# A change to a kernel

A Trainium2 kernel in raw Bass. Each change is traced through the code before it is run; then its result is given, and at the end why.

## The inputs

From the reference program:

~~~python
kernel_name = 'mk_adj_ffn_d1_adj_r2_10da6a'
_drawn_inputs = setup_inputs
def setup_inputs(seed: int=0):
    np.random.seed(seed)
    _w = jnp.asarray
    def _rec_inputs():
        import jax
        import jax.numpy as jnp
        _gk = jax.random.key(seed)
        x = -0.0002928 + 1 * jax.random.normal(jax.random.fold_in(_gk, 1), (128, 64, 128), jnp.float32)
        _a = jax.random.bernoulli(jax.random.fold_in(_gk, 2), 0.125, (64, 64))
        _a = jnp.logical_or(_a, jnp.swapaxes(_a, -1, -2))
        _a = jnp.logical_or(_a, jnp.eye(64, dtype=bool))
        adj = _a.astype(jnp.int32)
        return (x, adj)
    x, adj = _rec_inputs()
    def _L0_gnn_setup():
        import jax, jax.numpy as jnp
        import numpy as np
        ALPHA = 0.2
        key = jax.random.key(seed)
        k1, k2, k3, k4 = jax.random.split(key, 4)
        B, N, Din, Dout = (8, 1024, 128, 128)
        h = jax.random.normal(k1, (B, N, Din), dtype=jnp.float32)
        adj = jax.random.randint(k2, (N, N), 0, 2, dtype=jnp.int32)
        w_bound = float(np.sqrt(6.0 / (Din + Dout)))
        a_bound = float(np.sqrt(6.0 / (2 * Dout + 1)))
        W = jax.random.uniform(k3, (Din, Dout), dtype=jnp.float32, minval=-w_bound, maxval=w_bound)
        a = jax.random.uniform(k4, (2 * Dout, 1), dtype=jnp.float32, minval=-a_bound, maxval=a_bound)
        return {'h': h, 'adj': adj, 'W': W, 'a': a}
    _L0_gnn_all = _L0_gnn_setup()
    _L0_gnn_in = {k: v for k, v in _L0_gnn_all.items() if k in ('W', 'a')}
    del _L0_gnn_all
    def _L0_ffn_setup():
        import jax, jax.numpy as jnp
        import numpy as np
        B, S, D, H, E, K = (8, 4096, 128, 512, 8, 2)
        key = jax.random.key(seed)
        ks = jax.random.split(key, 7)
        s_in = 1.0 / np.sqrt(D)
        s_hid = 1.0 / np.sqrt(H)
        return {'x': jax.random.normal(ks[0], (B, S, D), dtype=jnp.float32), 'Wg': jax.random.uniform(ks[1], (E, D), jnp.float32, -s_in, s_in), 'bg': jax.random.uniform(ks[2], (E,), jnp.float32, -s_in, s_in), 'W1': jax.random.uniform(ks[3], (E, H, D), jnp.float32, -s_in, s_in), 'b1': jax.random.uniform(ks[4], (E, H), jnp.float32, -s_in, s_in), 'W2': jax.random.uniform(ks[5], (E, D, H), jnp.float32, -s_hid, s_hid), 'b2': jax.random.uniform(ks[6], (E, D), jnp.float32, -s_hid, s_hid)}
    _L0_ffn_all = _L0_ffn_setup()
    _L0_ffn_in = {k: v for k, v in _L0_ffn_all.items() if k in ('Wg', 'bg', 'W1', 'b1', 'W2', 'b2')}
    del _L0_ffn_all
    return {'x': x, 'adj': adj, 'L0_gnn_W': _L0_gnn_in['W'], 'L0_gnn_a': _L0_gnn_in['a'], 'L0_ffn_Wg': _L0_ffn_in['Wg'], 'L0_ffn_bg': _L0_ffn_in['bg'], 'L0_ffn_W1': _L0_ffn_in['W1'], 'L0_ffn_b1': _L0_ffn_in['b1'], 'L0_ffn_W2': _L0_ffn_in['W2'], 'L0_ffn_b2': _L0_ffn_in['b2']}
def setup_inputs(seed=0):
    import zlib
    import numpy as np
    out = dict(_drawn_inputs(seed))
    spreads = {}
    factors = {'L0_ffn_b1': 4.006, 'L0_ffn_b2': 3.186}
    for name, (base, spread) in spreads.items():
        noise = np.random.default_rng([zlib.crc32(name.encode()), seed]).standard_normal(out[name].shape)
        drawn = base * np.exp(spread * noise) if base else spread * noise
        out[name] = jnp.asarray(drawn.astype(out[name].dtype))
    for name, factor in factors.items():
        out[name] = (out[name] * factor).astype(out[name].dtype)
    return out
~~~

## The kernel

This version passes the check below. Parts that the changes do not touch are left out, as marked.

~~~python
import concourse.bass as bass
from concourse import mybir
from contextlib import ExitStack
F32 = mybir.dt.float32
F32R = mybir.dt.float32r
BF16 = mybir.dt.bfloat16
I32 = mybir.dt.int32
U32 = mybir.dt.uint32
ALU = mybir.AluOpType
ACT = mybir.ActivationFunctionType
AX = mybir.AxisListType.X
P = 128
NODES = 64
TOKENS = 128 * NODES
D = 128
H = 512
E = 8
SUB = 4
GROUP = SUB * P
GROUPS = TOKENS // GROUP
HC = H // P
WEIGHT, ID = D, D + 1
ROW = D + 2
CAP = TOKENS + GROUP
EPS = 1e-5
SLOPE = 0.2
BATCHES = [slice(0, 1), slice(1, 4), slice(4, 8), slice(8, 12), slice(12, GROUPS)]
BATCH = 4
FULL = TOKENS // GROUP
BUFS = 4
QUADS = 7
STAGES = 5
MASKED = -1e30
META = 4
FIRST = 1
C_IDENT = 0
C_BEFORE = C_IDENT + P
C_EXPERT = C_BEFORE + P
C_BASE = C_EXPERT + 2 * SUB * E
C_TOKEN = C_BASE + SUB * E
C_PAD = C_TOKEN + 2 * SUB
C_FULL = C_PAD + SUB
C_END = C_FULL + FULL
def shape_constants(np):
    c = np.zeros((P, C_END), np.float32)
    c[:, C_IDENT:C_IDENT + P] = np.eye(P)
    c[:, C_BEFORE:C_BEFORE + P] = np.triu(np.ones((P, P)), 1)
    c[:, C_EXPERT:C_BASE] = np.tile(np.arange(E), 2 * SUB)
    c[:, C_BASE:C_TOKEN] = np.tile(np.arange(E) * CAP, SUB)
    for k in range(2):
        c[:, C_TOKEN + k * SUB:C_TOKEN + (k + 1) * SUB] = (np.arange(P)[:, None] * SUB + np.arange(SUB)[None, :]
                                                           + k * TOKENS - GROUP)
    c[:, C_PAD:C_FULL] = 2 * TOKENS + np.arange(P)[:, None] * SUB + np.arange(SUB)[None, :]
    c[:, C_FULL:C_END] = GROUP * (np.arange(FULL) + 1)
    return c
def gnn_moe_kernel(nc, x, adj, w, wt, a, wg_t, bg, w1_t, b1_t, w2_t, b2_t, consts, out):
    ctx = ExitStack()
    with ctx:
        def sb(name, shape, dt=F32):
            return ctx.enter_context(nc.sbuf_tensor(name, shape, dt))
        def sem(name):
            return ctx.enter_context(nc.semaphore(name))
        slots = nc.dram_tensor("expert_slots", [E * CAP, ROW], F32, kind="Internal").ap()
        moe_rows = nc.dram_tensor("moe_rows", [2 * TOKENS + GROUP, D], F32, kind="Internal").ap()
        moe_groups = moe_rows[0:2 * TOKENS, :].rearrange("(k g p s) d -> k g p (s d)", k=2, s=SUB, p=P)
        x_groups = x.rearrange("(g s p) d -> g p s d", s=SUB, p=P)
        out_groups = out.rearrange("(g s p) d -> g p s d", s=SUB, p=P)
        cst = sb("cst", [P, C_END])
        ident = cst[:, C_IDENT:C_IDENT + P]
        expert_no = cst[:, C_EXPERT:C_BASE].rearrange("p (k s e) -> p k s e", k=2, s=SUB)
        ident_b = sb("ident_b", [P, P], BF16)
        before_b = sb("before_b", [P, P], BF16)
        ones_b = sb("ones_b", [P, P], BF16)
        minus_half = sb("minus_half", [P, BATCH, SUB])
        act_scratch = sb("act_scratch", [P, 1])
        pool_scratch = sb("pool_scratch", [P, 1])
        w_sb = sb("w_sb", [P, D])
        wt_sb = sb("wt_sb", [P, D])
        a_sb = sb("a_sb", [P, 2])
        a_rep = sb("a_rep", [P, 2, P])
        w_a = sb("w_a", [P, 2, P])
        adj_i = sb("adj_i", [P, P], I32)
        mask_b = sb("mask_b", [P, SUB, P], BF16)
        wg_sb = sb("wg_sb", [P, E])
        bg_sb = sb("bg_sb", [P, E])
        b1_sb = sb("b1_sb", [P, E, HC])
# ... lines 87 to 92 left out
        w2_lo = sb("w2_lo", [P, E, HC, D], F32R)
        pad_rows = sb("pad_rows", [P, SUB, ROW])
        x_all = sb("x_all", [P, GROUPS, SUB, D])
        bn1 = sb("bn1", [P, BATCH, SUB, 6])
        mv1 = sb("mv1", [P, GROUPS, SUB, 2])
        var1 = sb("var1", [P, GROUPS, SUB])
        rstd1 = sb("rstd1", [P, GROUPS, SUB])
        bn2 = sb("bn2", [P, SUB, 6])
        mv2 = sb("mv2", [P, SUB, 2])
        var2 = sb("var2", [P, SUB])
        rstd2 = sb("rstd2", [P, SUB])
        shift = sb("shift", [P, SUB])
        xn1 = sb("xn1", [P, SUB, D])
        xn1_t = sb("xn1_t", [P, GROUP])
        z = sb("z", [P, SUB, P])
        wh = sb("wh", [P, SUB, D])
        score = sb("score", [P, SUB, P])
        smax = sb("smax", [P, SUB])
        neg_max = sb("neg_max", [P, SUB])
        prob = sb("prob", [P, SUB, P])
        psum_row = sb("psum_row", [P, SUB])
        prob_t = sb("prob_t", [P, SUB, P])
        inv_sum = sb("inv_sum", [P, SUB])
        hrelu = sb("hrelu", [P, SUB, D])
        hexp = sb("hexp", [P, SUB, D])
# ... lines 118 to 161 left out
        def moe_in(k, g):
            first, second = ((w1_raw, w2_raw), (w1_hi, w2_hi))[k]
            if g < E:
                return first[:, g, :].bitcast(F32)
            return second[:, g - E, :, :].bitcast(F32).rearrange("p c d -> p (c d)")
        bank = [ctx.enter_context(nc.psum_tensor(f"bank{n}", [P, 512], F32)) for n in range(8)]
# ... lines 168 to 188 left out
        wa_ok = sem("wa_ok")
        mask_ok = sem("mask_ok")
        pads_ok = sem("pads_ok")
        hi_ok = sem("hi_ok")
        lo_ok = sem("lo_ok")
        stats1_ok = sem("stats1_ok")
        stats2_ok = sem("stats2_ok")
        aggr1_ok = sem("aggr1_ok")
        aggr2_ok = sem("aggr2_ok")
        var1_ok = sem("var1_ok")
        var2_ok = sem("var2_ok")
        rstd1_ok = sem("rstd1_ok")
        rstd2_ok = sem("rstd2_ok")
        shift_ok = sem("shift_ok")
        xn1_ok = sem("xn1_ok")
        xn1_ps = sem("xn1_ps")
        xn1_t_ok = sem("xn1_t_ok")
        z_ps = sem("z_ps")
        wh_ps = sem("wh_ps")
        z_ok = sem("z_ok")
        wh_ok = sem("wh_ok")
        score_ok = sem("score_ok")
        max_ok = sem("max_ok")
        neg_ok = sem("neg_ok")
        exp_ok = sem("exp_ok")
# ... lines 214 to 221 left out
        x2_ok = sem("x2_ok")
        xn2_ok = sem("xn2_ok")
        xn2_ps = sem("xn2_ps")
        xn2_t_ok = sem("xn2_t_ok")
# ... lines 226 to 275 left out
        def tiles(ap):
            return ap[:, :].rearrange("p (t j) -> p t j", t=SUB)
        def later(n):
            return not isinstance(n, int) or n > 0
        def by_steps(eng, step):
            def at(t):
                step(t, [t - n if 0 <= t - n < GROUPS else None for n in range(STAGES)], t % 2, t // 2)
            for t in range(6):
                at(t)
            with eng.Fori(3, GROUPS // 2) as m:
                for q in range(2):
                    step(2 * m + q, [2 * m + (q - n) for n in range(STAGES)], q, m)
            for t in range(GROUPS, GROUPS + STAGES - 1):
                at(t)
        def block_bounds(eng):
            eng.wait_ge(table_ok, 1)
            return [0] + [eng.value_load(until_i[0:1, e:e + 1], min_val=1, max_val=TOKENS * 2 // GROUP + E)
                          for e in range(E)]
        def pairs_and_rest(eng):
            eng.wait_ge(table_ok, 1)
            return [eng.value_load(until_i[0:1, E + n:E + n + 1], min_val=1, max_val=most) for n, most in ((0, E), (1, 2))]
        def all_sent(eng, pairs, rest):
            for b in range(2):
                eng.wait_ge(scattered[b], pairs * (16 * SUB) + 16 * SUB * QUADS)
            eng.wait_ge(scattered[2], rest * (16 * SUB) + 16 * SUB * QUADS)
            eng.wait_ge(scattered[3], 16 * SUB * (QUADS + 1))
        block = ctx.enter_context(nc.Block())
        @block.sync
        def _(sp):
# ... lines 305 to 324 left out
            def pass_on(m, q):
                g = 2 * m + q
                xn2_due, sent, passed = [v if isinstance(v, int) else nc.snap(v) for v in
                                         (SUB * g + SUB, 16 * 2 * SUB * m, 32 * g)]
                sp.wait_ge(xn2_ok, xn2_due)
                if later(m):
                    sp.wait_ge(rows_out[q], sent)
                if later(g):
                    sp.wait_ge(rowx_ok, passed)
                for k in range(2):
                    sp.dma_start(rows[q][:, k, :, 0:D], xn2[q][:, :, :]).then_inc(rowx_ok, 16)
# ... lines 336 to 346 left out
            def load_block(first_row, i):
                sp.wait_ge(xs_ps, i + FIRST)
                sp.wait_ge(meta_ok, i + FIRST)
                sp.dma_start(xs[:, :, :], slots[bass.ds(first_row, GROUP), :].rearrange("(p s) r -> p s r", s=SUB)
                             ).then_inc(xs_in, 16)
# ... lines 352 to 375 left out
                sp.dma_start(moe_in(0, g), moe_groups[0, g]).then_inc(moe_got[g], 16)
            all_sent(sp, pairs, rest)
            sp.sem_inc(due_met, 1)
            for g in range(GROUPS):
                sp.dma_start(moe_in(1, g), moe_groups[1, g]).then_inc(moe_got1[g], 16)
            for g in range(GROUPS):
                sp.wait_ge(final_ok, g + 1)
                sp.dma_start(out_groups[g], x_all[:, g, :, :]).then_inc(out_ok, 16)
            sp.wait_ge(out_ok, 16 * GROUPS)
        @block.gpsimd
        def _(pool):
            nc.gpsimd.memset(adj_i[:, :], 0).then_inc(int_zeros, 1)
            nc.gpsimd.memset(minus_half[:, :, :], -0.5)
            nc.gpsimd.memset(pad_rows[:, :, :], 0.0).then_inc(row_zeros, 1)
            pool.wait_ge(c_cst, 16)
            pool.wait_ge(row_zeros, 1)
            nc.gpsimd.tensor_copy(pad_rows[:, :, ID].bitcast(I32), cst[:, C_PAD:C_FULL]).then_inc(pads_ok, 1)
            def first_rstd(b):
                n = BATCHES[b].stop - BATCHES[b].start
                pool.wait_ge(var1_ok, b + 1)
                nc.gpsimd.tensor_tensor(rstd1[:, BATCHES[b], :], var1[:, BATCHES[b], :], minus_half[:, 0:n, :], ALU.pow
                                        ).then_inc(rstd1_ok, 1)
            def step(t, groups, q, m):
                _, _, gx, _, gr = groups
                if isinstance(t, int) and t == 0:
                    first_rstd(0)
                if gx is not None:
                    pool.wait_ge(var2_ok, gx + 1)
                    if later(gx):
                        pool.wait_ge(xn2_ok, SUB * gx)
                    nc.gpsimd.tensor_tensor(rstd2[:, :], var2[:, :], minus_half[:, 0, :], ALU.pow).then_inc(rstd2_ok, 1)
                if isinstance(t, int) and t + 1 < len(BATCHES):
                    first_rstd(t + 1)
                if gr is not None:
                    pool.wait_ge(slot_ok, gr + 1)
                    pool.wait_ge(rowx_ok, 32 * (gr + 1))
                    pool.sem_inc(stood, 1)
                    for k in range(2):
                        for j in range(SUB):
                            nc.gpsimd.indirect_dma_start(
                                out=slots, out_offset=bass.IndirectOffsetOnAxis(
                                    ap=slot_i[q][:, k * SUB + j:k * SUB + j + 1], axis=0),
                                in_=rows[q][:, k, j, :], in_offset=None).then_inc(rows_out[q], 16)
            by_steps(pool, step)
            pairs, rest = pairs_and_rest(pool)
            def send_rows(i, b):
                pool.wait_ge(ys_ok, i + (FIRST + 2))
                pool.sem_inc(stood, 1)
                for t in range(SUB):
                    nc.gpsimd.indirect_dma_start(
                        out=moe_rows, out_offset=bass.IndirectOffsetOnAxis(ap=ysi[b][:, t:t + 1], axis=0),
                        in_=ys[b][:, t, :], in_offset=None).then_inc(scattered[b], 16)
            with pool.Fori(0, QUADS) as m:
                for b in range(BUFS):
                    send_rows(BUFS * m + b, b)
            with pool.Fori(0, pairs) as n:
                for b in range(2):
                    send_rows(2 * n + (BUFS * QUADS + b), b)
            with pool.Fori(0, rest) as r:
                send_rows(2 * pairs + r + BUFS * QUADS, 2)
            send_rows(2 * pairs + rest + BUFS * QUADS, 3)
            all_sent(pool, pairs, rest)
        @block.scalar
        def _(act):
            act.wait_ge(c_cst, 16)
            nc.scalar.copy(act_scratch[:, :], cst[:, 0:1]).then_inc(yb_ok, FIRST)
            def high_halves(e):
                act.wait_ge(c_w1, 16)
                act.wait_ge(c_w2, 16)
                nc.scalar.copy(w1_hi[:, bass.ds(e, 1), :].rearrange("p e h -> p (e h)"),
                               w1_raw[:, bass.ds(e, 1), :].rearrange("p e h -> p (e h)"))
                nc.scalar.copy(w2_hi[:, bass.ds(e, 1), :, :].rearrange("p e c d -> p (e c d)"),
                               w2_raw[:, bass.ds(e, 1), :, :].rearrange("p e c d -> p (e c d)")).then_inc(hi_ok, 1)
            act.wait_ge(wa_ps, 1)
            nc.scalar.copy(w_a[:, :, :], ps_setup[:, 0:2 * P].rearrange("p (k j) -> p k j", k=2)).then_inc(wa_ok, 1)
            def step(t, groups, q, m):
                g0, g1, gx, gl, _ = groups
                if g1 is not None:
                    act.wait_ge(neg_ok, g1 + 1)
                    if later(g1):
                        act.wait_ge(prob_ps, g1)
                    for j in range(SUB):
                        nc.scalar.activation(prob[:, j, :], score[:, j, :], ACT.Exp, bias=neg_max[:, j:j + 1],
                                             accum_out=psum_row[:, j:j + 1]).then_inc(exp_ok, 1)
                if g1 is not None:
                    act.wait_ge(prob_ps, g1 + 1)
                    if later(g1):
                        act.wait_ge(av_ps, g1)
                    nc.scalar.copy(prob_t[:, :, :], tiles(ps_tp)).then_inc(prob_t_ok, 1)
                if g0 is not None:
                    act.wait_ge(xn1_ps, g0 + 1)
                    if later(g0):
                        act.wait_ge(wh_ps, g0)
                    nc.scalar.copy(xn1_t[:, :], ps_t1[:, :]).then_inc(xn1_t_ok, 1)
                if gl is not None:
                    act.wait_ge(gap_ok, gl + 1)
                    nc.scalar.activation(gap_e[:, :], gap[:, :], ACT.Exp).then_inc(gape_ok, 1)
                if g1 is not None:
                    act.wait_ge(av_ps, g1 + 1)
                    act.wait_ge(inv_ok, g1 + 1)
                    if later(g1):
                        act.wait_ge(xr_ok, g1)
                        act.wait_ge(u_ok, g1)
                    for j in range(SUB):
                        last = nc.scalar.activation(hrelu[:, j, :], tiles(ps_av)[:, j, :], ACT.Relu, scale=inv_sum[:, j:j + 1])
                    last.then_inc(hrelu_ok, 1)
                    for j in range(SUB):
                        last = nc.scalar.activation(hexp[:, j, :], tiles(ps_av)[:, j, :], ACT.Exp, scale=inv_sum[:, j:j + 1])
                    last.then_inc(hexp_ok, 1)
                if g0 is not None:
                    act.wait_ge(z_ps, g0 + 1)
                    if later(g0):
                        act.wait_ge(score_ok, g0)
                    nc.scalar.copy(z[:, :, :], tiles(ps_z)).then_inc(z_ok, 1)
                if gx is not None:
                    act.wait_ge(shift_ok, gx + 1)
                    if later(gx - 1):
                        act.wait_ge(rowx_ok, 32 * (gx - 1))
                    for j in range(SUB):
                        nc.scalar.activation(xn2[q][:, j, :], x_all[:, bass.ds(gx, 1), j, :].rearrange("p g d -> p (g d)"), ACT.Identity, bias=shift[:, j:j + 1],
                                             scale=rstd2[:, j:j + 1]).then_inc(xn2_ok, 1)
                if gx is not None:
                    act.wait_ge(xn2_ps, gx + 1)
                    if later(gx):
                        act.wait_ge(gate_ps, gx)
                    nc.scalar.copy(xn2_t[:, :], ps_t3[:, :]).then_inc(xn2_t_ok, 1)
                if g0 is not None:
                    act.wait_ge(wh_ps, g0 + 1)
                    nc.scalar.copy(wh[:, :, :], tiles(ps_wh)).then_inc(wh_ok, 1)
                if not isinstance(t, int) and q == 0:
                    high_halves(m - 3)
                if isinstance(t, int) and GROUPS <= t < GROUPS + 3:
                    high_halves(t - GROUPS + 5)
            by_steps(act, step)
            bounds = block_bounds(act)
            act.wait_ge(c_b1, 16)
            act.wait_ge(c_b2, 16)
            def round_x(i):
                act.wait_ge(xs_ps, i + FIRST + 1)
                nc.scalar.copy(xh[:, :], ps_x[:, :]).then_inc(xh_ok, 1)
            round_x(0)
            act.wait_ge(pads_ok, 1)
# ... lines 518 to 535 left out
        def _(dve):
# ... lines 537 to 549 left out
            for k in range(2):
                last = nc.vector.tensor_scalar(a_rep[:, k, :], ones_b[:, :], a_sb[:, k:k + 1], None, ALU.mult)
            last.then_inc(a_rep_ok, 1)
            dve.wait_ge(c_adj0, 16)
            dve.wait_ge(c_adj1, 16)
            for t in range(SUB):
                last = nc.vector.tensor_scalar(mask_b[:, t, :], adj_i[:, :], 0, MASKED, ALU.is_le, ALU.mult)
            last.then_inc(mask_ok, 1)
            def first_stats(b):
                for g in range(BATCHES[b].start, BATCHES[b].stop):
                    dve.wait_ge(x_in[g % 2], 16 * (g // 2 + 1))
                    for j in range(SUB):
                        last = nc.vector.bn_stats(bn1[:, g - BATCHES[b].start, j, :], x_all[:, g, j, :])
                last.then_inc(stats1_ok, 1)
                dve.wait_ge(stats1_ok, b + 1)
                for g in range(BATCHES[b].start, BATCHES[b].stop):
                    for j in range(SUB):
                        last = nc.vector.bn_aggr(mv1[:, g, j, :], bn1[:, g - BATCHES[b].start, j, :])
                last.then_inc(aggr1_ok, 1)
                dve.wait_ge(aggr1_ok, b + 1)
                nc.vector.tensor_scalar(var1[:, BATCHES[b], :], mv1[:, BATCHES[b], :, 1], EPS, None, ALU.add).then_inc(var1_ok, 1)
            def step(t, groups, q, m):
                g0, g1, gx, gl, gr = groups
                if isinstance(t, int) and t == 0:
                    first_stats(0)
                if gr is not None:
                    dve.wait_ge(rank_ps, gr + 1)
                    dve.wait_ge(base_ok, gr + 1)
                    nc.vector.tensor_tensor(rank[:, :, :], ps_rank.rearrange("p (t e) -> p t e", t=SUB),
                                            base[:, :, :], ALU.add).then_inc(rank_ok, 1)
                    nc.vector.tensor_tensor(count_f[:, bass.ds(gr + 1, 1), :].rearrange("p g e -> p (g e)"), ps_count,
                                            count_f[:, bass.ds(gr, 1), :].rearrange("p g e -> p (g e)"), ALU.add
                                            ).then_inc(count_ok, 1)
                if gx is not None:
                    dve.wait_ge(hrelu_ok, gx + 1)
                    nc.vector.tensor_tensor(xr[:, :, :], hrelu[:, :, :],
                                            x_all[:, bass.ds(gx, 1), :, :].rearrange("p g s d -> p (g s) d"), ALU.add
                                            ).then_inc(xr_ok, 1)
                if gr is not None:
                    dve.wait_ge(rank_ok, gr + 1)
                    nc.vector.tensor_tensor(slot_p[:, :, :, :], chosen[:, :, :, :],
                                            rank[:, None, :, :].to_broadcast([P, 2, SUB, E]), ALU.mult
                                            ).then_inc(slotp_ok, 1)
                    dve.wait_ge(count_ok, gr + 1)
                    nc.vector.tensor_tensor(base[:, :, :], count_f[:, bass.ds(gr + 1, 1), :].to_broadcast([P, SUB, E]),
                                            cst[:, C_BASE:C_TOKEN].rearrange("p (t e) -> p t e", t=SUB), ALU.add
                                            ).then_inc(base_ok, 1)
                if gx is not None:
                    dve.wait_ge(hexp_ok, gx + 1)
                    nc.vector.tensor_scalar(u[:, :, :], hexp[:, :, :], 1.0, -1.0, ALU.min, ALU.add).then_inc(u_ok, 1)
                if gx is not None:
                    dve.wait_ge(u_ok, gx + 1)
                    nc.vector.tensor_tensor(x_all[:, bass.ds(gx, 1), :, :].rearrange("p g s d -> p (g s) d"),
                                            xr[:, :, :], u[:, :, :], ALU.add).then_inc(x2_ok, 1)
                if gr is not None:
                    dve.wait_ge(slotp_ok, gr + 1)
                    if later(m - 2):
                        dve.wait_ge(rows_out[q], 16 * 2 * SUB * (m - 2))
                    with nc.allow_low_precision(reason="one term of a sum is a slot's number, the others are zero"):
                        nc.vector.tensor_reduce(slot_i[q][:, :], slot_p[:, :, :, :].rearrange("p k t e -> p (k t) e"),
                                                AX, ALU.add).then_inc(slot_ok, 1)
                if gx is not None:
                    dve.wait_ge(x2_ok, gx + 1)
                if g1 is not None:
                    dve.wait_ge(z_ok, g1 + 1)
                    nc.vector.scalar_tensor_tensor(score[:, :, :], z[:, :, :], SLOPE, z[:, :, :], ALU.mult, ALU.max
                                                   ).then_inc(score_ok, 1)
                if g1 is not None:
                    dve.wait_ge(score_ok, g1 + 1)
                    nc.vector.tensor_reduce(smax[:, :], score[:, :, :], AX, ALU.max).then_inc(max_ok, 1)
                for j in range(SUB):
                    if gx is not None:
                        last = nc.vector.bn_stats(bn2[:, j, :], x_all[:, bass.ds(gx, 1), j, :].rearrange("p g d -> p (g d)"))
                        if j == SUB - 1:
                            last.then_inc(stats2_ok, 1)
                    if j == 0 and g1 is not None:
                        dve.wait_ge(max_ok, g1 + 1)
                        nc.vector.tensor_scalar(neg_max[:, :], smax[:, :], -1.0, None, ALU.mult).then_inc(neg_ok, 1)
                if gx is not None:
                    dve.wait_ge(stats2_ok, gx + 1)
                if gl is not None:
                    if later(gl):
                        dve.wait_ge(rowid_ok, gl)
                        dve.wait_ge(token_ok, gl)
                    nc.vector.tensor_scalar(token_f[:, :, :], token_f[:, :, :], float(GROUP), None, ALU.add).then_inc(token_ok, 1)
                if gx is not None:
                    for j in range(SUB):
                        last = nc.vector.bn_aggr(mv2[:, j, :], bn2[:, j, :])
                    last.then_inc(aggr2_ok, 1)
                if gx is not None:
                    dve.wait_ge(aggr2_ok, gx + 1)
                    nc.vector.tensor_scalar(var2[:, :], mv2[:, :, 1], EPS, None, ALU.add).then_inc(var2_ok, 1)
                if g0 is not None:
                    if not later(t - 6):
                        dve.wait_ge(rstd1_ok, 1 + sum(g0 >= batch.start for batch in BATCHES[1:]))
                    if later(g0):
                        dve.wait_ge(xn1_ps, g0)
                    for j in range(SUB):
                        nc.vector.tensor_scalar(xn1[:, j, :], x_all[:, bass.ds(g0, 1), j, :].rearrange("p g d -> p (g d)"),
                                                mv1[:, bass.ds(g0, 1), j, 0], rstd1[:, bass.ds(g0, 1), j],
                                                ALU.subtract, ALU.mult
                                                ).then_inc(xn1_ok, 1)
                if gl is not None:
                    if not later(gl):
                        dve.wait_ge(c_bg, 16)
                    dve.wait_ge(gate_ps, gl + 1)
                    nc.vector.tensor_tensor(logit[:, :, :], ps_gate.rearrange("p (t e) -> p t e", t=SUB),
                                            bg_sb[:, None, :].to_broadcast([P, SUB, E]), ALU.add).then_inc(logit_ok, 1)
                    dve.wait_ge(logit_ok, gl + 1)
                    dve.sem_inc(met, 1)
# ... lines 660 to 670 left out
                    nc.vector.tensor_tensor(chosen[:, :, :, :], expert_no,
                                            top_f[:, :, :, None].to_broadcast([P, 2, SUB, E]), ALU.is_equal
                                            ).then_inc(chosen_ok, 1)
                    if later(gl):
                        dve.wait_ge(rowid_ok, gl)
                    nc.vector.tensor_tensor(above[:, :], top_f[:, 0, :], top_f[:, 1, :], ALU.is_gt).then_inc(above_ok, 1)
                if g1 is not None:
                    dve.wait_ge(exp_ok, SUB * g1 + SUB)
                    if later(g1):
                        dve.wait_ge(hexp_ok, g1)
                    nc.vector.reciprocal(inv_sum[:, :], psum_row[:, :]).then_inc(inv_ok, 1)
                if gl is not None:
                    dve.wait_ge(chosen_ok, gl + 1)
                    if later(gl):
                        dve.wait_ge(rank_ps, gl)
                    nc.vector.tensor_tensor(chosen_b[:, :, :], chosen[:, 0, :, :], chosen[:, 1, :, :], ALU.add
                                            ).then_inc(chosenb_ok, 1)
                if gx is not None:
                    dve.wait_ge(rstd2_ok, gx + 1)
                    if later(gx):
                        dve.wait_ge(xn2_ok, SUB * gx)
                    nc.vector.scalar_tensor_tensor(shift[:, :], mv2[:, :, 0], -1.0, rstd2[:, :], ALU.mult, ALU.mult
                                                   ).then_inc(shift_ok, 1)
                if gl is not None:
                    dve.wait_ge(gape_ok, gl + 1)
                    nc.vector.tensor_scalar(gap_1[:, :], gap_e[:, :], 1.0, None, ALU.add).then_inc(gap1_ok, 1)
                if gl is not None:
                    if later(m + (q - 2)):
                        dve.wait_ge(rows_out[1 - q], 16 * 2 * SUB * (m + (q - 2)))
                    dve.wait_ge(gap1_ok, gl + 1)
                    nc.vector.reciprocal(rows[1 - q][:, 0, :, WEIGHT], gap_1[:, :]).then_inc(p1_ok, 1)
                    dve.wait_ge(p1_ok, gl + 1)
                    nc.vector.tensor_tensor(rows[1 - q][:, 1, :, WEIGHT], gap_e[:, :], rows[1 - q][:, 0, :, WEIGHT], ALU.mult
                                            ).then_inc(p2_ok, 1)
                    dve.wait_ge(token_ok, gl + 1)
                    dve.wait_ge(above_ok, gl + 1)
                    nc.vector.scalar_tensor_tensor(rows[1 - q][:, 0, :, ID].bitcast(I32), above[:, :], float(TOKENS), token_f[:, 0, :],
                                                   ALU.mult, ALU.add)
                    nc.vector.scalar_tensor_tensor(rows[1 - q][:, 1, :, ID].bitcast(I32), above[:, :], -float(TOKENS), token_f[:, 1, :],
                                                   ALU.mult, ALU.add).then_inc(rowid_ok, 1)
                if isinstance(t, int) and t + 1 < len(BATCHES):
                    first_stats(t + 1)
                if not isinstance(t, int) and q == 1:
                    low_halves(m - 3)
                if isinstance(t, int) and GROUPS < t < GROUPS + 4:
                    low_halves(t - GROUPS + 4)
            def low_halves(e):
                dve.wait_ge(hi_ok, e + 1)
                for lo, raw, hi in ((w1_lo[:, bass.ds(e, 1), :], w1_raw[:, bass.ds(e, 1), :], w1_hi[:, bass.ds(e, 1), :]),
                                    (w2_lo[:, bass.ds(e, 1), :, :], w2_raw[:, bass.ds(e, 1), :, :],
                                     w2_hi[:, bass.ds(e, 1), :, :])):
                    flat = "p e h -> p (e h)" if raw is not None and len(raw.shape) == 3 else "p e c d -> p (e c d)"
                    last = nc.vector.tensor_tensor(lo.rearrange(flat), raw.rearrange(flat), hi.rearrange(flat).bitcast(F32),
                                                   ALU.subtract)
                last.then_inc(lo_ok, 1)
            by_steps(dve, step)
            dve.wait_ge(count_ok, GROUPS)
            nc.vector.tensor_copy(count_i[:, :], count_f[:, GROUPS, :])
            nc.vector.tensor_scalar(blocks_f[:, :], count_f[:, GROUPS, :], float(GROUP - 1), 1.0 / GROUP, ALU.add, ALU.mult
                                    ).then_inc(blocks_ok, 1)
            dve.wait_ge(blocks_ok, 1)
# ... lines 732 to 736 left out
            dve.wait_ge(blocks_ok, 4)
            nc.vector.tensor_tensor_scan(until_f[:, :], ones8[:, :], blocks_m[:, :], 0.0, ALU.mult, ALU.add).then_inc(blocks_ok, 1)
            dve.wait_ge(blocks_ok, 5)
            nc.vector.tensor_copy(until_i[:, 0:E], until_f[:, :])
            nc.vector.tensor_scalar(until_i[:, E:E + 1], until_f[:, E - 1:E], 0.5, 0.75 - FULL, ALU.mult, ALU.add
                                    ).then_inc(blocks_ok, 1)
            dve.wait_ge(blocks_ok, 6)
# ... lines 744 to 747 left out
            dve.wait_ge(blocks_ok, 7)
            nc.vector.scalar_tensor_tensor(blocks_f[:, 0:1], pairs_f[:, :], -2.0, until_f[:, E - 1:E], ALU.mult, ALU.add
                                           ).then_inc(blocks_ok, 1)
            nc.vector.scalar_tensor_tensor(low_f[:, :], pairs_f[:, :], -2.0, until_f[:, E - 2:E - 1], ALU.mult, ALU.add
                                           ).then_inc(blocks_ok, 1)
            dve.wait_ge(blocks_ok, 9)
            nc.vector.tensor_reduce(due_f[:, :, :], short[:, :, :, :], AX, ALU.add).then_inc(blocks_ok, 1)
            dve.wait_ge(blocks_ok, 10)
            nc.vector.tensor_scalar(low_f[:, :], low_f[:, :], float(QUADS - BUFS * QUADS), float(QUADS), ALU.add, ALU.max
                                    ).then_inc(blocks_ok, 1)
            nc.vector.tensor_scalar(until_i[:, E + 1:E + 2], blocks_f[:, 0:1], float(BUFS * QUADS + 1), None, ALU.subtract)
            dve.wait_ge(blocks_ok, 12)
            nc.vector.tensor_scalar(until_i[:, E + 2:E + 3], low_f[:, :], 16.0 * SUB, None, ALU.mult)
            nc.vector.tensor_scalar(due_i[:, :, :], due_f[:, :, :], 16.0 * 2 * SUB, 16.0 * 2 * SUB, ALU.mult, ALU.max
                                    ).then_inc(table_ok, 1)
            pairs, rest = pairs_and_rest(dve)
            def low_x(i):
                dve.wait_ge(xh_ok, i + 1)
                nc.vector.tensor_tensor(xl[:, :], ps_x[:, :], xh[:, :].bitcast(F32), ALU.subtract).then_inc(xl_ok, 1)
            def keep_meta(i):
                dve.wait_ge(xs_in, 16 * (i + 1))
                nc.vector.tensor_copy(meta[:, bass.ds(i & (META - 1), 1), :, :].rearrange("p n t k -> p (n t) k"),
                                      xs[:, :, WEIGHT:ROW]).then_inc(meta_ok, 1)
            def weigh(i, b, sent):
                kept = (i + META) & (META - 1)
                dve.wait_ge(meta_ok, i + FIRST + 1)
                dve.wait_ge(yt_ps, i + 2)
                if later(sent):
                    dve.wait_ge(scattered[b], sent * (16 * SUB))
                nc.vector.tensor_tensor(ys[b][:, :, :], tiles(ps_yt), meta[:, bass.ds(kept, 1), :, 0].rearrange("p n t -> p (n t)")
                                        [:, :, None].to_broadcast([P, SUB, D]), ALU.mult)
                nc.vector.tensor_copy(ysi[b][:, :], meta[:, bass.ds(kept, 1), :, 1].rearrange("p n t -> p (n t)").bitcast(I32)
                                      ).then_inc(ys_ok, 1)
# ... lines 781 to 795 left out
            def turn(i, b, sent):
                halve_hidden(i + 1)
                weigh(i, b, sent)
# ... lines 799 to 812 left out
            for g in range(GROUPS):
                dve.wait_ge(moe_got[g], 16)
                x2 = x_all[:, g, :, :].rearrange("p s d -> p (s d)")
                nc.vector.tensor_tensor(x2, x2, moe_in(0, g), ALU.add).then_inc(sum_ok, 1)
            for g in range(GROUPS):
                dve.wait_ge(moe_got1[g], 16)
                dve.wait_ge(sum_ok, g + 1)
                x2 = x_all[:, g, :, :].rearrange("p s d -> p (s d)")
                nc.vector.tensor_tensor(x2, x2, moe_in(1, g), ALU.add).then_inc(final_ok, 1)
        @block.tensor
        def _(pe):
# ... lines 824 to 827 left out
            nc.tensor.matmul(ps_setup[:, P:2 * P], wt_sb[:, :], a_rep[:, 1, :], start=True, stop=True).then_inc(wa_ps, 1)
            def step(t, groups, q, m):
                g0, g1, gx, gl, _ = groups
                if g1 is not None:
# ... lines 832 to 837 left out
                if g0 is not None:
                    if later(g0):
                        pe.wait_ge(xn1_t_ok, g0)
                    for j in range(SUB):
                        pe.wait_ge(xn1_ok, SUB * g0 + (j + 1))
                        last = nc.tensor.transpose(tiles(ps_t1)[:, j, :], xn1[:, j, :], ident)
                    last.then_inc(xn1_ps, 1)
# ... lines 845 to 863 left out
                if g0 is not None:
                    pe.wait_ge(xn1_t_ok, g0 + 1)
                    if later(g0):
                        pe.wait_ge(z_ok, g0)
                    else:
                        pe.wait_ge(wa_ok, 1)
# ... lines 870 to 876 left out
                if gx is not None:
                    if later(gx):
                        pe.wait_ge(xn2_t_ok, gx)
                    for j in range(SUB):
                        pe.wait_ge(xn2_ok, SUB * gx + (j + 1))
                        last = nc.tensor.transpose(tiles(ps_t3)[:, j, :], xn2[q][:, j, :], ident)
                    last.then_inc(xn2_ps, 1)
                if g0 is not None:
                    if later(g0):
                        pe.wait_ge(wh_ok, g0)
                    else:
                        pe.wait_ge(c_w, 16)
# ... lines 889 to 904 left out
            def transpose_x(i):
                pe.wait_ge(xs_in, 16 * (i + 1))
                for t in range(SUB):
                    last = nc.tensor.transpose(ps_x[:, t * P:(t + 1) * P], xs[:, t, 0:D], ident)
                last.then_inc(xs_ps, 1)
            def transpose_y(i):
                pe.wait_ge(yb_ok, i + (FIRST + 1))
                pe.wait_ge(ys_ok, i + (1 + FIRST))
                for t in range(SUB):
                    last = nc.tensor.transpose(ps_yt[:, t * D:(t + 1) * D], yb[:, t * P:(t + 1) * P], ident)
                last.then_inc(yt_ps, 1)
# ... lines 916 to 941 left out
def kernel(x, adj, L0_gnn_W, L0_gnn_a, L0_ffn_Wg, L0_ffn_bg, L0_ffn_W1, L0_ffn_b1, L0_ffn_W2, L0_ffn_b2):
# ... lines 943 to 945 left out
    def laid(v):
        return np.ascontiguousarray(v)
# ... lines 948 to 963 left out
    aps = {n: nc.dram_tensor(n, v.shape, mybir.dt.from_np(v.dtype), kind="ExternalInput").ap() for n, v in arrays.items()}
    out = nc.dram_tensor("out", (TOKENS, D), F32, kind="ExternalOutput").ap()
# ... lines 966 to 969 left out
~~~

## The check

Each version is built for the chip and then run in the instruction-level simulator with its race detector on. The run must end, and the outputs must be finite and agree with the reference within bounds. A version can fail by a data race, a semaphore race, a deadlock, NaN or inf, wrong values, a read of memory that it has not written, or a refusal by the build. The simulator fills memory that was never written with NaN and refuses most reads of bytes that still belong to an earlier tile.

## Change 1, to the kernel above

~~~diff
--- before.py
+++ after.py
@@ -71,7 +71,9 @@
         ident_b = sb("ident_b", [P, P], BF16)
         before_b = sb("before_b", [P, P], BF16)
         ones_b = sb("ones_b", [P, P], BF16)
-        minus_half = sb("minus_half", [P, BATCH, SUB])
+        log_v = sb("log_v", [P, BATCH, SUB])
+        root = sb("root", [P, BATCH, SUB])
+        square = sb("square", [P, BATCH, SUB])
         act_scratch = sb("act_scratch", [P, 1])
         pool_scratch = sb("pool_scratch", [P, 1])
         w_sb = sb("w_sb", [P, D])
@@ -102,6 +104,9 @@
         var2 = sb("var2", [P, SUB])
         rstd2 = sb("rstd2", [P, SUB])
         shift = sb("shift", [P, SUB])
+        log2_v = sb("log2_v", [P, SUB])
+        root2 = sb("root2", [P, SUB])
+        square2 = sb("square2", [P, SUB])
         xn1 = sb("xn1", [P, SUB, D])
         xn1_t = sb("xn1_t", [P, GROUP])
         z = sb("z", [P, SUB, P])
@@ -198,6 +203,12 @@
         var1_ok = sem("var1_ok")
         var2_ok = sem("var2_ok")
         rstd1_ok = sem("rstd1_ok")
+        log1_ok = sem("log1_ok")
+        root1_ok = sem("root1_ok")
+        square1_ok = sem("square1_ok")
+        log2_ok = sem("log2_ok")
+        root2_ok = sem("root2_ok")
+        square2_ok = sem("square2_ok")
         rstd2_ok = sem("rstd2_ok")
         shift_ok = sem("shift_ok")
         xn1_ok = sem("xn1_ok")
@@ -385,27 +396,12 @@
         @block.gpsimd
         def _(pool):
             nc.gpsimd.memset(adj_i[:, :], 0).then_inc(int_zeros, 1)
-            nc.gpsimd.memset(minus_half[:, :, :], -0.5)
             nc.gpsimd.memset(pad_rows[:, :, :], 0.0).then_inc(row_zeros, 1)
             pool.wait_ge(c_cst, 16)
             pool.wait_ge(row_zeros, 1)
             nc.gpsimd.tensor_copy(pad_rows[:, :, ID].bitcast(I32), cst[:, C_PAD:C_FULL]).then_inc(pads_ok, 1)
-            def first_rstd(b):
-                n = BATCHES[b].stop - BATCHES[b].start
-                pool.wait_ge(var1_ok, b + 1)
-                nc.gpsimd.tensor_tensor(rstd1[:, BATCHES[b], :], var1[:, BATCHES[b], :], minus_half[:, 0:n, :], ALU.pow
-                                        ).then_inc(rstd1_ok, 1)
             def step(t, groups, q, m):
-                _, _, gx, _, gr = groups
-                if isinstance(t, int) and t == 0:
-                    first_rstd(0)
-                if gx is not None:
-                    pool.wait_ge(var2_ok, gx + 1)
-                    if later(gx):
-                        pool.wait_ge(xn2_ok, SUB * gx)
-                    nc.gpsimd.tensor_tensor(rstd2[:, :], var2[:, :], minus_half[:, 0, :], ALU.pow).then_inc(rstd2_ok, 1)
-                if isinstance(t, int) and t + 1 < len(BATCHES):
-                    first_rstd(t + 1)
+                gr = groups[4]
                 if gr is not None:
                     pool.wait_ge(slot_ok, gr + 1)
                     pool.wait_ge(rowx_ok, 32 * (gr + 1))
@@ -448,8 +444,16 @@
                                w2_raw[:, bass.ds(e, 1), :, :].rearrange("p e c d -> p (e c d)")).then_inc(hi_ok, 1)
             act.wait_ge(wa_ps, 1)
             nc.scalar.copy(w_a[:, :, :], ps_setup[:, 0:2 * P].rearrange("p (k j) -> p k j", k=2)).then_inc(wa_ok, 1)
+            def first_root(b):
+                n = BATCHES[b].stop - BATCHES[b].start
+                act.wait_ge(var1_ok, b + 1)
+                nc.scalar.activation(log_v[:, 0:n, :], var1[:, BATCHES[b], :], ACT.Ln).then_inc(log1_ok, 1)
+                act.wait_ge(log1_ok, b + 1)
+                nc.scalar.activation(root[:, 0:n, :], log_v[:, 0:n, :], ACT.Exp, scale=-0.5).then_inc(root1_ok, 1)
             def step(t, groups, q, m):
                 g0, g1, gx, gl, _ = groups
+                if isinstance(t, int) and t == 0:
+                    first_root(0)
                 if g1 is not None:
                     act.wait_ge(neg_ok, g1 + 1)
                     if later(g1):
@@ -470,6 +474,11 @@
                 if gl is not None:
                     act.wait_ge(gap_ok, gl + 1)
                     nc.scalar.activation(gap_e[:, :], gap[:, :], ACT.Exp).then_inc(gape_ok, 1)
+                if gx is not None:
+                    act.wait_ge(var2_ok, gx + 1)
+                    nc.scalar.activation(log2_v[:, :], var2[:, :], ACT.Ln).then_inc(log2_ok, 1)
+                    act.wait_ge(log2_ok, gx + 1)
+                    nc.scalar.activation(root2[:, :], log2_v[:, :], ACT.Exp, scale=-0.5).then_inc(root2_ok, 1)
                 if g1 is not None:
                     act.wait_ge(av_ps, g1 + 1)
                     act.wait_ge(inv_ok, g1 + 1)
@@ -502,6 +511,8 @@
                 if g0 is not None:
                     act.wait_ge(wh_ps, g0 + 1)
                     nc.scalar.copy(wh[:, :, :], tiles(ps_wh)).then_inc(wh_ok, 1)
+                if isinstance(t, int) and t + 1 < len(BATCHES):
+                    first_root(t + 1)
                 if not isinstance(t, int) and q == 0:
                     high_halves(m - 3)
                 if isinstance(t, int) and GROUPS <= t < GROUPS + 3:
@@ -568,6 +579,16 @@
                 last.then_inc(aggr1_ok, 1)
                 dve.wait_ge(aggr1_ok, b + 1)
                 nc.vector.tensor_scalar(var1[:, BATCHES[b], :], mv1[:, BATCHES[b], :, 1], EPS, None, ALU.add).then_inc(var1_ok, 1)
+            def first_rstd(b):
+                n = BATCHES[b].stop - BATCHES[b].start
+                dve.wait_ge(root1_ok, b + 1)
+                nc.vector.tensor_tensor(square[:, 0:n, :], root[:, 0:n, :], root[:, 0:n, :], ALU.mult).then_inc(square1_ok, 1)
+                dve.wait_ge(square1_ok, 2 * b + 1)
+                nc.vector.scalar_tensor_tensor(square[:, 0:n, :], square[:, 0:n, :], -0.5, var1[:, BATCHES[b], :], ALU.mult, ALU.mult
+                                               ).then_inc(square1_ok, 1)
+                dve.wait_ge(square1_ok, 2 * b + 2)
+                nc.vector.scalar_tensor_tensor(rstd1[:, BATCHES[b], :], square[:, 0:n, :], 1.5, root[:, 0:n, :], ALU.add, ALU.mult
+                                               ).then_inc(rstd1_ok, 1)
             def step(t, groups, q, m):
                 g0, g1, gx, gl, gr = groups
                 if isinstance(t, int) and t == 0:
@@ -640,7 +661,8 @@
                     dve.wait_ge(aggr2_ok, gx + 1)
                     nc.vector.tensor_scalar(var2[:, :], mv2[:, :, 1], EPS, None, ALU.add).then_inc(var2_ok, 1)
                 if g0 is not None:
-                    if not later(t - 6):
+                    if isinstance(g0, int) and g0 in [batch.start for batch in BATCHES]:
+                        first_rstd([batch.start for batch in BATCHES].index(g0))
                         dve.wait_ge(rstd1_ok, 1 + sum(g0 >= batch.start for batch in BATCHES[1:]))
                     if later(g0):
                         dve.wait_ge(xn1_ps, g0)
@@ -686,22 +708,34 @@
                     nc.vector.tensor_tensor(chosen_b[:, :, :], chosen[:, 0, :, :], chosen[:, 1, :, :], ALU.add
                                             ).then_inc(chosenb_ok, 1)
                 if gx is not None:
-                    dve.wait_ge(rstd2_ok, gx + 1)
-                    if later(gx):
-                        dve.wait_ge(xn2_ok, SUB * gx)
-                    nc.vector.scalar_tensor_tensor(shift[:, :], mv2[:, :, 0], -1.0, rstd2[:, :], ALU.mult, ALU.mult
-                                                   ).then_inc(shift_ok, 1)
+                    dve.wait_ge(root2_ok, gx + 1)
+                    nc.vector.tensor_tensor(square2[:, :], root2[:, :], root2[:, :], ALU.mult).then_inc(square2_ok, 1)
                 if gl is not None:
                     dve.wait_ge(gape_ok, gl + 1)
                     nc.vector.tensor_scalar(gap_1[:, :], gap_e[:, :], 1.0, None, ALU.add).then_inc(gap1_ok, 1)
+                if gx is not None:
+                    dve.wait_ge(square2_ok, 2 * gx + 1)
+                    nc.vector.scalar_tensor_tensor(square2[:, :], square2[:, :], -0.5, var2[:, :], ALU.mult, ALU.mult
+                                                   ).then_inc(square2_ok, 1)
                 if gl is not None:
                     if later(m + (q - 2)):
                         dve.wait_ge(rows_out[1 - q], 16 * 2 * SUB * (m + (q - 2)))
                     dve.wait_ge(gap1_ok, gl + 1)
                     nc.vector.reciprocal(rows[1 - q][:, 0, :, WEIGHT], gap_1[:, :]).then_inc(p1_ok, 1)
+                if gx is not None:
+                    dve.wait_ge(square2_ok, 2 * gx + 2)
+                    if later(gx):
+                        dve.wait_ge(xn2_ok, SUB * gx)
+                    nc.vector.scalar_tensor_tensor(rstd2[:, :], square2[:, :], 1.5, root2[:, :], ALU.add, ALU.mult).then_inc(rstd2_ok, 1)
+                if gl is not None:
                     dve.wait_ge(p1_ok, gl + 1)
                     nc.vector.tensor_tensor(rows[1 - q][:, 1, :, WEIGHT], gap_e[:, :], rows[1 - q][:, 0, :, WEIGHT], ALU.mult
                                             ).then_inc(p2_ok, 1)
+                if gx is not None:
+                    dve.wait_ge(rstd2_ok, gx + 1)
+                    nc.vector.scalar_tensor_tensor(shift[:, :], mv2[:, :, 0], -1.0, rstd2[:, :], ALU.mult, ALU.mult
+                                                   ).then_inc(shift_ok, 1)
+                if gl is not None:
                     dve.wait_ge(token_ok, gl + 1)
                     dve.wait_ge(above_ok, gl + 1)
                     nc.vector.scalar_tensor_tensor(rows[1 - q][:, 0, :, ID].bitcast(I32), above[:, :], float(TOKENS), token_f[:, 0, :],
~~~

### Trace

1. The diff, hunk by hunk.
- Hunks 1 and 2: `minus_half` goes. New SBUF tensors are `log_v`, `root`, `square` as [P, 4, 4] and `log2_v`, `root2`, `square2` as [P, 4].
- Hunk 3: six new semaphores, `log1_ok`, `root1_ok`, `square1_ok`, `log2_ok`, `root2_ok`, `square2_ok`.
- Hunk 4 (GpSimd): the memset, `first_rstd` and the `rstd2` pow go, with their waits on `var1_ok`, `var2_ok` and `xn2_ok`.
- Hunk 5 (ScalarE): `first_root(b)` does Ln into `log_v` and Exp into `root`; it is called for b = 0 at t = 0.
- Hunk 6 (ScalarE): Ln and Exp for `gx`, after the `gap_e` Exp, waiting on `var2_ok`.
- Hunk 7 (ScalarE): `first_root(t + 1)` at the end of steps 0 to 3.
- Hunk 8 (VectorE): `first_rstd(b)`, one Newton step into `rstd1`.
- Hunk 9 (VectorE): the guard `not later(t - 6)` is replaced by a test that `g0` is an int and a batch start.
- Hunk 10 (VectorE): a Newton step into `rstd2` through `square2`; `shift` moves later.

2. The schedule of `by_steps`. `GROUPS` = 8192 / 512 = 16. Steps t = 0 to 5 are unrolled with Python ints. `Fori(3, GROUPS // 2)` runs m = 3 to 7, so t = 6 to 15, where `2 * m + (q - n)` is a register expression. Steps 16 to 19 are ints again, and `g0` = t is out of range there, so it is None. `g0` is therefore an int only for groups 0 to 5.

3. The batch starts are 0, 1, 4, 8, 12. The passing GpSimd code called `first_rstd(0)` at t = 0 and `first_rstd(t + 1)` for t + 1 < 5, so all five batches were done by step 3. The new call stands under `if isinstance(g0, int) and g0 in [batch.start for batch in BATCHES]`.
- g0 = 0 gives b = 0.
- g0 = 1 gives b = 1.
- g0 = 2, 3, 5: no call.
- g0 = 4 gives b = 2.
- g0 = 8 is m = 4, q = 0, and g0 = 12 is m = 6, q = 0. Both are inside `Fori`, where `isinstance(g0, int)` is false.

Is `first_rstd(3)` or `first_rstd(4)` called anywhere else? The diff holds no other call, and the GpSimd writer is removed. `rstd1[:, 8:16, :]` has no writer, while the `xn1` instruction reads `rstd1[:, bass.ds(g0, 1), j]` for every g0. At t = 8 it would read unwritten bytes, if the run gets there.

4. The wait `dve.wait_ge(rstd1_ok, 1 + sum(...))` asks for 1, 2 and 3 at g0 = 0, 1, 4. These match the increments of the three calls. Nothing waits for 4 or 5, so the missing calls cause no hang.

5. `root` is one buffer for all batches; is its reuse ordered? ScalarE writes `root[:, 0:n, :]` for b = 0 at the start of step 0, and for b = 1, 2, 3, 4 at the ends of steps 0, 1, 2, 3. VectorE reads it in steps 0, 1 and 4.
- b = 1 over b = 0: ScalarE waits `var1_ok` ≥ 2, and earlier in step 0 `xn1_ps` ≥ 1. That follows `xn1_ok`, which follows `rstd1_ok` ≥ 1, the last read of `root`. Ordered.
- b = 2 over b = 1: ScalarE step 1 waits `xn1_ps` ≥ 2, behind `rstd1_ok` ≥ 2. Ordered likewise.
- b = 3 over b = 2: ScalarE writes at the end of step 2, after `var1_ok` ≥ 4, but VectorE consumes b = 2 only in step 4. VectorE step 3 waits `xn2_ok` ≥ 4 and `root2_ok` ≥ 2; the latter comes from ScalarE step 3, after `first_root(3)` was issued. So batch 2's root is overwritten before it is used.
- b = 4: written at the end of ScalarE step 3. VectorE reads in step 4 behind `root1_ok` ≥ 3 only, which leaves the read racing the b = 4 write unless another wait covers it.

These are a race or wrong values at step 4, reached only if steps 2 and 3 complete.

6. The new ScalarE wait in step 2, the first step with `gx` (g0 = 2, g1 = 1, gx = 0). ScalarE order is:
- `wait_ge(neg_ok, 2)`, then four Exps
- `wait_ge(prob_ps, 2)`, then the `prob_t` copy
- `act.wait_ge(xn1_ps, g0 + 1)`, that is `xn1_ps` ≥ 3, then the `xn1_t` copy
- `act.wait_ge(var2_ok, 1)`, then Ln and Exp

VectorE step 2 issues `xr` (needs `hrelu_ok` ≥ 1, from ScalarE step 1), `u`, the `x_all` update, `score`, `neg_max`, `bn_aggr`, `var2`, then `xn1` for group 2. `var2_ok` comes before `xn1_ok`, so it is met by the time `xn1_ps` reaches 3. No cycle here.

7. The VectorE side of step 2, after `xn1`. It waits `exp_ok` ≥ 8, met early in ScalarE's step, and writes `inv_sum`. It then waits `root2_ok` ≥ 1. ScalarE produces that after `var2_ok` and before its own wait on `inv_ok`, so it arrives. `shift_ok` follows, and ScalarE waits for it only later in the step. The step ends.

8. With `gl` present (step 3: gx = 1, gl = 0), ScalarE waits `gap_ok` ≥ 1 before the Ln. The `gap_ok` increment is not printed; lines 660 to 670, inside the `gl` block after `logit`, are left out. If it sits there it precedes `dve.wait_ge(root2_ok, ...)`, as the passing wait on `gape_ok` just after also requires. The block needs `gate_ps`, which hangs on `xn2_t_ok` of the earlier step. No deadlock shows in the printed lines, so step 4 of the schedule is reached.

9. `root2`, `square2`, `log2_v` reuse. `square2_ok` counts two per group: waits 2gx + 1 and 2gx + 2 fit (1, 2; 3, 4; last 31, 32). The next write of `root2` follows `var2_ok` ≥ gx + 2. The previous reads finished under `rstd2_ok` ≥ gx + 1, which VectorE waited for before `shift`. `var2` is rewritten after that same wait and after `root2_ok`. `rstd2` and `shift` are rewritten behind `xn2_ok` ≥ SUB·gx. `log2_v` is rewritten after `var2_ok`, which follows `root2_ok` of the last group. All closed.

10. Back to the b = 4 write against VectorE step 4 (g0 = 4, g1 = 3, gx = 2, gl = 1, gr = 0). The ScalarE-fed waits before `first_rstd(2)` are `hrelu_ok` ≥ 3, `hexp_ok` ≥ 3 and `z_ok` ≥ 4. All are incremented in ScalarE step 3, before `first_root(4)` at its end. `root1_ok` ≥ 3 names `first_root(2)`. `rank_ps` hangs on VectorE's step 3. No printed wait reaches past `first_root(4)`. ScalarE's side waits `var1_ok` ≥ 5 (end of VectorE step 3) and `log1_ok`, neither after the read. So the write of `root[:, 0:4, :]` with `then_inc(root1_ok, 1)` to 5 and the read in `tensor_tensor(square, root, root)` are unordered. The b = 3 write is covered through `root2_ok`, and it only makes the values wrong.

11. `log_v` in `first_root(4)` against the Exp read of b = 3: the waits between pass through VectorE (`var1_ok` ≥ 5 follows `root2_ok` ≥ 2, a later ScalarE instruction). This is probably ordered, and it would be the same class of fault if not.

12. Legality and arithmetic. All operands are fp32 SBUF from partition 0. The Trainium skill, ScalarE: Activation LUTs, lists a set holding both exp and ln. `root·(1.5 − 0.5·root²·var)` is the right Newton step, and `var` > 0 by `EPS`. Growth is 240 bytes per partition. The semaphore total cannot be formed from the printed lines.

13. Forecast. The first fault met is the unordered access to `root` at schedule step 4, between ScalarE's `first_root(4)` and VectorE's `first_rstd(2)`; no semaphore links them on any schedule. Wrong `rstd1` for groups 4 to 7 comes with it. The unwritten `rstd1[:, 8:16, :]` is just as certain but is read only at step 8. The race detector should stop the run first.

Verdict before the run: it fails with a data race (chance of passing: 1 in 100).

### Result

The version failed with a data race.

~~~text
RaceCondition: Single-core race (core 0)
READ(root) without proper synchronization with prior op WRITE(root) which is Activation instruction #78, but this READ is only synchronized with Activation instructions through #70.
Prior Instruction I-1144 : ACT Activation wait:S[log1_ok]>=5 out=[dt.float32@root_set:[[16, 128], [1, 16]]] in=[dt.float32@log_v_set:[[16, 128], [1, 16]], 0, -0.5, 0] func=ActivationFunctionType.Exp  update:S[root1_ok]++1
Current Instruction I-2310 : DVE TensorTensor wait:S[root1_ok]>=3 out=[dt.float32@square_set:[[16, 128], [1, 16]]] in=[dt.float32@root_set:[[16, 128], [1, 16]], dt.float32@root_set:[[16, 128], [1, 16]]] op=AluOpType.mult  update:S[square1_ok]++1
~~~

## Trying a fix

Step 10 found it: `root1_ok` ≥ 3 belongs to the `first_rstd(2)` read, `log1_ok` ≥ 5 to the `first_root(4)` write. The batch-start guard sets it off. Step-by-step consumption, drained before `xn1`, orders reuse of `root` and also supplies step 3's missing batches.

~~~diff
--- before.py
+++ after.py
@@ -662,7 +662,7 @@
                     nc.vector.tensor_scalar(var2[:, :], mv2[:, :, 1], EPS, None, ALU.add).then_inc(var2_ok, 1)
                 if g0 is not None:
-                    if isinstance(g0, int) and g0 in [batch.start for batch in BATCHES]:
-                        first_rstd([batch.start for batch in BATCHES].index(g0))
-                        dve.wait_ge(rstd1_ok, 1 + sum(g0 >= batch.start for batch in BATCHES[1:]))
+                    if isinstance(g0, int) and g0 < len(BATCHES):
+                        first_rstd(g0)
+                        dve.wait_ge(rstd1_ok, g0 + 1)
                     if later(g0):
                         dve.wait_ge(xn1_ps, g0)
~~~

Steps 0 to 4 now consume batches 0 to 4. ScalarE's `xn1_ps` wait in step b follows `rstd1_ok` ≥ b + 1, so `first_root(b + 1)` comes after every read of `root`. All 16 groups get `rstd1` before `Fori`. The new waits for `root1_ok` ≥ 3, 4, 5 need only ScalarE's preceding step, so a deadlock is unlikely. Later loop steps, not yet exercised, and left-out lines remain the risk. Chance of passing: 88 in 100.

The patched version passed the check.

The run confirms the cure: the check passed through all later steps (the patched version was not run on a chip). It adds order: the `xn1` of groups 2, 3 and 4 now waits for the `rstd1` of the third, fourth and fifth batches, which groups 4, 8 and 12 are the first to need. A separate slot of `root` per batch would also stop the overwriting, but the call guard would still need mending.

## Why change 1 failed

The rule behind the message: a read on one engine and a write of the same bytes on another have to be ordered one way or the other, so an engine that refills one scratch buffer has to be ordered against its reader. Before the change, GpSimd computed each batch's `rstd1` straight from `var1`, in slices of their own, with no shared buffer between.

A chip would meet the fault too (not run). By the code, `first_root(3)` is issued ahead of ScalarE work that VectorE awaits in step 3, so groups 4 to 7 get a Newton step from another batch's root, and `rstd1[:, 8:16, :]` stays unwritten.

The trace in hindsight. Step 10 decided it; steps 3 and 5 laid the ground. One figure in step 12 is false: the six new tensors take 240 bytes per partition, but `minus_half` (64 bytes) is removed, so the growth is 176 bytes. It does not bear on the result.

The results settle step 8's doubt, which rested on left-out lines for `gap_ok`, `gate_ps` and TensorE: schedule step 4 was reached in the failing version, and the patched version ran to its end. Step 10's remark on `rank_ps` rested on an unprinted increment. The `log_v` doubt of step 11 was not reported in either run. The read of unwritten `rstd1[:, 8:16, :]` from step 3 was never reached, because the race stopped the failing version at step 4; the patched version writes those bytes.

To carry over. When work moves to a producer on one engine and a consumer on another through a single scratch buffer, list the step at which each batch is written and read, and check that every overwrite waits for the previous read. Also check that a call guarded by `isinstance(..., int)` is reached for every batch, since the group indices inside this kernel's `Fori` are not ints.
